# A change to a kernel

A Trainium2 kernel in raw Bass. Each change is traced through the code before it is run; then its result is given, and at the end why.

## The inputs

From the reference program:

~~~python
kernel_name = 'mk_prb_d2_jaxref_r8_03ef42'
~~~

The reference program's inputs, by name, type and shape:

~~~text
L0_attn_x: float32 [4, 1024, 128]
L0_attn_Wq: float32 [128, 128]
L0_attn_Wk: float32 [128, 128]
L0_attn_Wv: float32 [128, 128]
L0_attn_Wo: float32 [128, 128]
L0_attn_bo: float32 [128]
L0_ffn_gate_w: float32 [128, 8]
L0_ffn_gate_b: float32 [8]
L0_ffn_expert_w: float32 [8, 128, 128]
L0_ffn_expert_b: float32 [8, 128]
L1_attn_W_q: float32 [128, 128]
L1_attn_W_k: float32 [128, 128]
L1_attn_W_v: float32 [128, 128]
L1_attn_W_o: float32 [128, 128]
L1_attn_gn_weight: float32 [128]
L1_attn_gn_bias: float32 [128]
L1_ffn_n1_w: float32 [128]
L1_ffn_n2_w: float32 [128]
L1_ffn_wq: float32 [128, 128]
L1_ffn_wk: float32 [128, 128]
L1_ffn_wv: float32 [128, 128]
L1_ffn_wo: float32 [128, 128]
L1_ffn_qn_w: float32 [8]
L1_ffn_kn_w: float32 [8]
L1_ffn_gate_w: float32 [4, 128]
L1_ffn_e0_up: float32 [256, 128]
L1_ffn_e0_down: float32 [128, 256]
L1_ffn_e1_w1: float32 [256, 128]
L1_ffn_e1_w2: float32 [256, 128]
L1_ffn_e1_down: float32 [128, 256]
L1_ffn_e2_l1: float32 [256, 128]
L1_ffn_e2_l2: float32 [256, 256]
L1_ffn_e2_l3: float32 [256, 256]
L1_ffn_e2_l4: float32 [128, 256]
L1_ffn_e3_down: float32 [128, 128]
L1_ffn_e3_up: float32 [256, 128]
L1_ffn_e3_out: float32 [128, 256]
~~~

## The kernel

This version passes the check below. Parts that the changes do not touch are left out, as marked.

~~~python
from contextlib import ExitStack
import numpy as np
import concourse.bass as bass
from concourse import mybir
F32 = mybir.dt.float32
BF16 = mybir.dt.bfloat16
U8 = mybir.dt.uint8
ALU = mybir.AluOpType
ACT = mybir.ActivationFunctionType
AX_X = mybir.AxisListType.X
P = 128
D = 128
# ... lines 13 to 152 left out
class Done:
# ... lines 154 to 160 left out
    def before(self, who, ch):
        return 1 + len(self.events[who]) * ch
def stage_first(nc, c):
# ... lines 164 to 176 left out
    done = Done(nc, "p1_", {
        "pe_a": ["T"], "act_a": ["XT"], "dve_a": ["VAR", "XN"], "pool_a": ["RSTD"],
        "pe_b": ["LG", "Q", "K", "V", "M0", "M1", "WT", "WB", "M2", "M3"],
        "act_b": ["EXP", "QH", "KH", "V", "WT"],
        "dve_b": ["LGT", "LG", "QR", "KR", "WTS", "BASE"],
        "pool_b": ["BASE", "QL", "KL"]})
    at, before = done.at, done.before
# ... lines 184 to 189 left out
    with ph, nc.Block() as block:
        @block.vector
        def _(dve):
# ... lines 193 to 205 left out
            def norm(i, s):
                ch, t0 = 2 * i + s, TB * i + TC * s
                dve.wait_ge(done["pool_a"], at("pool_a", ch, "RSTD"))
                dve.wait_ge(done["pe_a"], before("pe_a", ch))
# ... lines 210 to 216 left out
            def behind(i, s, nxt):
# ... lines 218 to 224 left out
                dve.wait_ge(done["pe_b"], at("pe_b", ch, "LG"))
                gb = tab(c, "gate_b").unsqueeze(1).to_broadcast([P, TC, E0])
                dve.tensor_tensor(lg[:, :, :], c.ps[:, bV, 0:TC * E0].rearrange("p (t e) -> p t e", e=E0), gb,
                                  ALU.add).then_inc(done["dve_b"], 1)
                dve.wait_ge(done["dve_b"], at("dve_b", ch, "LGT"))
                link(dve.tensor_reduce(mx[:, 0, :], lg[:, :, :], AX_X, ALU.max))
                dve.tensor_tensor(lg[:, :, :], lg[:, :, :], bc(0), ALU.subtract).then_inc(done["dve_b"], 1)
                if nxt:
                    statistics(*nxt)
                for n, (a, bank) in enumerate((("QH", bQ), ("KH", bK))):
                    dve.wait_ge(done["act_b"], at("act_b", ch, a))
                    dve.wait_ge(done["pool_b"], before("pool_b", ch))
                    dve.tensor_tensor(rest[:, n, :], c.ps[:, bank, :], parts[:, s, n, 0, :],
                                      ALU.subtract).then_inc(done["dve_b"], 1)
# ... lines 239 to 247 left out
                dve.tensor_tensor(wts[:, :, :], lg[:, :, :], bc(2), ALU.mult).then_inc(done["dve_b"], 1)
                if nxt:
                    norm(*nxt)
                dve.wait_ge(done["pe_b"], at("pe_b", ch, "WB"))
                dve.wait_ge(done["pool_b"], at("pool_b", ch, "BASE"))
                dve.tensor_tensor(mix[:, :, :], c.ps[:, bV, :].rearrange("p (t d) -> p t d", d=D),
                                  c.acc_all[:, bass.ds(t0, TC), :], ALU.add).then_inc(done["dve_b"], 1)
                dve.wait_ge(done["dve_b"], at("dve_b", ch, "BASE"))
                assert links[0] == LINKS
                for j in range(TC):
                    dve.wait_ge(done["pe_b"], at("pe_b", ch, f"M{j}"))
# ... lines 259 to 277 left out
        def _(pool):
# ... lines 279 to 286 left out
            def behind(i, s, nxt):
# ... lines 288 to 293 left out
                for n, src in enumerate(("QR", "KR")):
                    pool.wait_ge(done["dve_b"], at("dve_b", ch, src))
# ... lines 296 to 303 left out
        def _(act):
# ... lines 305 to 307 left out
            def behind(i, s, nxt):
                ch = 2 * i + s
                act.wait_ge(done["dve_b"], at("dve_b", ch, "LG"))
                act.activation(ge[:, :, :], lg[:, :, :], ACT.Exp).then_inc(done["act_b"], 1)
                for n, (k, bank) in enumerate((("Q", bQ), ("K", bK))):
                    act.wait_ge(done["pe_b"], at("pe_b", ch, k))
                    act.wait_ge(stored[s], 16 + 32 * i)
                    act.activation(parts[:, s, n, 0, :], c.ps[:, bank, :], ACT.Copy).then_inc(done["act_b"], 1)
                act.wait_ge(done["pe_b"], at("pe_b", ch, "V"))
# ... lines 317 to 319 left out
                act.wait_ge(done["pe_b"], at("pe_b", ch, "WT"))
# ... lines 321 to 344 left out
        def _(pe):
            tile = lambda j: slice(j * P, (j + 1) * P)
            def turn(i, s):
                ch = 2 * i + s
                pe.wait_ge(done["dve_a"], at("dve_a", ch, "XN"))
                pe.wait_ge(done["act_a"], before("act_a", ch))
# ... lines 351 to 353 left out
            def behind(i, s, nxt):
                ch = 2 * i + s
                b = done["pe_b"]
# ... lines 357 to 367 left out
                pe.wait_ge(done["dve_b"], before("dve_b", ch))
                pe.wait_ge(done["act_b"], before("act_b", ch))
# ... lines 370 to 373 left out
                pe.wait_ge(done["dve_b"], at("dve_b", ch, "LGT"))
# ... lines 375 to 377 left out
                pe.wait_ge(done["dve_b"], at("dve_b", ch, "WTS"))
# ... lines 379 to 394 left out
def stage_attention(nc, c, name, layer, v_all, out_all):
# ... lines 396 to 417 left out
    with ph, nc.Block() as block:
# ... lines 419 to 484 left out
        def _(act):
# ... lines 486 to 494 left out
            def group(n, before):
                for k in range(NE):
                    for hh in range(G):
                        step(n, k, hh)
                        if (k, hh) == (1, 1) and before:
# ... lines 500 to 573 left out
                ins.then_inc(s_filled, 1)
            def scores(n, i, s, k, hh):
                j, q0, w = EXP_STEPS[k]
                if k == 0 and hh == 0:
                    pe.wait_ge(e_rows[s], 16 * 4 * (i + 1))
                pair, a = hh // 2, hh % 2
                rows = slice(ROWS * a, ROWS * (a + 1))
                at = T * pair
                pe.wait_ge(x_taken, 4 * NE * n + 4 * k + hh + 1)
                pe.matmul(c.ps[:, XB + a, 0:w], ke[rows, s, at + P * j:at + P * (j + 1)], qe[rows, s, at + q0:at + q0 + w],
                          start=True, stop=True).then_inc(x_filled, 1)
            def values(n, s, k):
                j, q0, w = EXP_STEPS[k]
                if k == 0:
                    pe.wait_ge(v_staged, n + 1)
                if k in DIAG:
                    pe.wait_ge(masked, len(DIAG) * n + DIAG.index(k) + 1)
                else:
                    pe.wait_ge(x_taken, 2 + 4 * NE * n + 4 * (k + 1))
                half = q0 // CH
                for hh in range(G):
                    ins = pe.matmul(c.ps[32 * hh:32 * hh + 32, OB + half, q0 - CH * half:q0 - CH * half + w],
                                    c.vst[:, s, G * j + hh, :], prob[:, k % 4, hh, 0:w],
                                    start=(j == 0), stop=(j == 4 * half + 3))
                ins.then_inc(pv_done, 1)
            def group(n, i, s, first=False, follow=2):
                todo = ring_uses(n, i, s, first, follow)
                for k in range(NE):
                    mine = [u for u in todo if u[-1] == k]
                    for u in mine[:1]:
                        ring_use(*u)
                    scores(n, i, s, k, 0)
                    scores(n, i, s, k, 1)
                    if k >= 2:
                        if k == 2 and not first:
                            pe.wait_ge(o_read, n)
                        values(n, s, k - 2)
                    elif not first:
                        values(n - 1, 1 - s, NE - 2 + k)
                    scores(n, i, s, k, 2)
                    for u in mine[1:2]:
                        ring_use(*u)
                    scores(n, i, s, k, 3)
                    for u in mine[2:]:
                        ring_use(*u)
            for u in first_uses():
                ring_use(*u)
            group(0, 0, 0, first=True)
            group(1, 0, 1)
            with pe.Fori(1, N // 2 - 1) as i:
                for s in range(2):
                    group(2 * i + s, i, s)
            group(N - 2, N // 2 - 1, 0, follow=1)
            group(N - 1, N // 2 - 1, 1, follow=0)
            for k in (NE - 2, NE - 1):
                values(N - 1, 1, k)
            ring_use(*last_turn())
    c.norms += N
def by_group(ap4, t, n):
    return ap4[:, :, t:t + n, :].rearrange("p g t d -> p t g d")
def stage_between(nc, c):
    ph = ExitStack()
    sb = lambda name, shape, dt=F32: ph.enter_context(nc.sbuf_tensor("p3_" + name, shape, dt))
    sem = lambda name: nc.alloc_semaphore("p3_" + name)
    aos, aoT = sb("aos", [P, TC, D]), sb("aoT", [P, CH])
    stats, mv = sb("stats", [P, TC, 6]), sb("mv", [P, TC, 2])
    var_eps, rstd = sb("var_eps", [P, TC]), sb("rstd", [P, TC])
    ms, r1 = sb("ms", [P, TC]), sb("r1", [P, 2, TC])
    xn, xnT, hT = sb("xn", [P, TC, D]), sb("xnT", [P, 2, CH]), sb("hT", [P, 2, CH])
    rqk = sb("rqk", [P, 2, 2, CH])
    qhead = sb("qhead", [P, 2 * G, CH])
    ktok, vtok = sb("ktok", [P, TC, D]), sb("vtok", [P, TC, D])
    vhead = c.vst[:, :, :, :].rearrange("p s n r -> p (s n r)").rearrange("p (u r) -> p u r", u=TC * NG)
    sc = sb("sc", [P, 4, G * P])
    qk, sq = sb("qk", [P, TC, 2 * D]), sb("sq", [P, TC, 2 * D])
    hs, hr = sb("hs", [P, TC * 2 * H]), sb("hr", [P, TC * 2 * H])
    state, step = sb("state", [P, 2, TC, D]), sb("step", [P, TC, D])
    parts = sb("parts", [P, 2, 3, CH], BF16)
    rest = sb("rest", [P, 2, CH])
    chain_a, chain_b, hs_chain, pool_chain, cleared = (sem(n) for n in ("chain_a", "chain_b", "hs_chain", "pool_chain", "cleared"))
    done = Done(nc, "p3_", {
        "pe_a": ["T_AO", "WO", "T_XN", "RQ", "RK", "KV"], "act_a": ["AOT", "XNT", "HT", "XN1", "QHEAD"],
        "dve_a": ["X1", "VAR", "XN", "MS", "RQ", "RK", "QHEAD", "KTOK"], "pool_a": ["AO", "RSTD", "R1"],
        "pe_b": ["U", "F0", "F1", "F2", "F3", "Y", "TQ", "TK"],
        "act_b": ["V", "F0", "F1", "F2", "F3", "SQRT", "Y", "FQH", "FKH"],
        "dve_b": ["STATE", "HS", "QK", "YSTAT", "FQR", "FKR"],
        "pool_b": ["SQ", "FQL", "FKL"]})
    at, before = done.at, done.before
    scored, masked, valued = sem("scored"), sem("masked"), sem("valued")
    stored = [sem("stored0"), sem("stored1")]
    NR = TC * NG
    with ph, nc.Block() as block:
        @block.gpsimd
        def _(pool):
            for who in done.events:
                pool.sem_inc(done[who], 1)
            pool.sem_inc(scored, 1)
            pool.sem_inc(masked, 2)
            pool.sem_inc(valued, 4)
            for ahead in stored:
                pool.sem_inc(ahead, 16)
            pool.memset(vhead[:, :, :], 0.0).then_inc(cleared, 1)
            def low_parts(ch, n, src):
                pool.wait_ge(done["dve_b"], at("dve_b", ch, src))
                fixed(pool)
                pool.tensor_copy(parts[:, n, 1, :], rest[:, n, :]).then_inc(pool_chain, 1)
                pool.wait_ge(pool_chain, 2 * ch + n + 1)
                pool.tensor_tensor(parts[:, n, 2, :], rest[:, n, :], parts[:, n, 1, :], ALU.subtract).then_inc(done["pool_b"], 1)
            def gather(i, s):
                ch = 2 * i + s
                pool.wait_ge(done["pe_a"], before("pe_a", ch))
                fixed(pool)
                pool.tensor_copy(aos[:, :, :].rearrange("p t (g d) -> p t g d", g=NG),
                                 by_group(c.ao_all[:, bass.ds(NG * i, NG), :, :], TC * s, TC)).then_inc(done["pool_a"], 1)
            def powers(i, s):
                ch = 2 * i + s
                pool.wait_ge(done["dve_a"], at("dve_a", ch, "VAR"))
                pool.tensor_tensor(rstd[:, :], var_eps[:, :], c.neghalf[:, 0:TC], ALU.pow).then_inc(done["pool_a"], 1)
                pool.wait_ge(done["dve_a"], at("dve_a", ch, "MS"))
                pool.tensor_tensor(r1[:, s, :], ms[:, :], c.neghalf[:, 0:TC], ALU.pow).then_inc(done["pool_a"], 1)
            def ahead_all(i, s):
                gather(i, s)
                powers(i, s)
            def behind(i, s, nxt):
                ch = 2 * i + s
                if nxt:
                    gather(*nxt)
                pool.wait_ge(done["act_b"], at("act_b", ch, "F3"))
                pool.tensor_tensor(sq[:, :, :], qk[:, :, :], qk[:, :, :], ALU.mult).then_inc(done["pool_b"], 1)
                if nxt:
                    powers(*nxt)
                low_parts(ch, 0, "FQR")
                low_parts(ch, 1, "FKR")
            in_phases(pool, ahead_all, behind)
        @block.scalar
        def _(act):
            def high_part(ch, n, what):
                act.wait_ge(done["pe_b"], at("pe_b", ch, what))
                act.wait_ge(stored[n], 16 * (1 + ch))
                act.activation(parts[:, n, 0, :], c.ps[:, 2 + n, :], ACT.Copy, scale=col(c, ("qn_w", "kn_w")[n])).then_inc(done["act_b"], 1)
            def turned_outputs(i, s):
                act.wait_ge(done["pe_a"], at("pe_a", 2 * i + s, "T_AO"))
                act.activation(aoT[:, :], c.ps[:, 0, :], ACT.Copy).then_inc(done["act_a"], 1)
            def normed(i, s):
                act.wait_ge(done["pe_a"], at("pe_a", 2 * i + s, "T_XN"))
                act.activation(xnT[:, s, :], c.ps[:, 0, :], ACT.Copy).then_inc(done["act_a"], 1)
                act.activation(hT[:, s, :], c.ps[:, 0, :], ACT.Copy, scale=col(c, "n1_w")).then_inc(done["act_a"], 1)
            def kept(i, s):
                act.activation(c.xn1_all[:, bass.ds(TB * i + TC * s, TC), :], xn[:, :, :], ACT.Copy).then_inc(done["act_a"], 1)
            def heads_of_q(i, s):
                ch = 2 * i + s
                act.wait_ge(scored, 1 + NR * ch)
                act.wait_ge(done["dve_a"], at("dve_a", ch, "RQ"))
                for hh in range(G):
                    ins = act.activation(qhead[:, hh, :], rqk[:, s, 0, :], ACT.Copy, scale=c.head_cols[:, hh:hh + 1])
                ins.then_inc(done["act_a"], 1)
            def ahead_all(i, s):
                turned_outputs(i, s)
                normed(i, s)
                kept(i, s)
                heads_of_q(i, s)
            def behind(i, s, nxt):
                ch = 2 * i + s
                act.wait_ge(valued, 4 + NR * ch)
                act.wait_ge(done["dve_a"], at("dve_a", ch, "KTOK"))
                kv = c.ps[:, 6:8, :].rearrange("p b (t x d) -> p (b t) x d", x=2, d=D)
                for hh in range(G):
                    a = (4 * DH + DH) * hh
                    act.activation(vhead[:, :, a:a + DH].rearrange("p (t g) d -> p t g d", g=NG),
                                   kv[:, :, 1, :].rearrange("p t (g r) -> p t g r", g=NG)[:, :, :, DH * hh:DH * (hh + 1)], ACT.Copy)
                act.activation(vtok[:, :, :], kv[:, :, 1, :], ACT.Copy).then_inc(done["act_b"], 1)
                if nxt:
                    turned_outputs(*nxt)
                act.wait_ge(done["pool_a"], at("pool_a", ch, "R1"))
                for j in range(TC):
                    act.wait_ge(done["pe_b"], at("pe_b", ch, f"F{j}"))
                    act.activation(qk[:, j, :], c.ps[:, 2 + j % 2, 0:2 * D], ACT.Copy, scale=r1[:, s, j:j + 1])
                    t = TC * s + j
                    act.activation(c.v_all[:, bass.ds(NG * i, NG), t:t + 1, :].rearrange("p g o d -> p (g o) d"),
                                   c.ps[:, 2 + j % 2, 2 * D:3 * D].rearrange("p (g d) -> p g d", g=NG), ACT.Copy,
                                   scale=r1[:, s, j:j + 1]).then_inc(done["act_b"], 1)
                if nxt:
                    normed(*nxt)
                act.wait_ge(done["dve_b"], at("dve_b", ch, "HS"))
                act.activation(hr[:, :], hs[:, :], ACT.Sqrt).then_inc(done["act_b"], 1)
                if nxt:
# ... lines 760 to 769 stand in the diff
        def _(dve):
            def residual(i, s):
                ch, t0 = 2 * i + s, TB * i + TC * s
                dve.wait_ge(done["pe_a"], at("pe_a", ch, "WO"))
                dve.tensor_tensor(c.x_all[:, bass.ds(t0, TC), :], c.ps[:, 1, :].rearrange("p (t d) -> p t d", d=D),
                                  c.acc_all[:, bass.ds(t0, TC), :], ALU.add).then_inc(done["dve_a"], 1)
                dve.wait_ge(done["dve_a"], at("dve_a", ch, "X1"))
                fixed(dve)
                for j in range(TC):
                    ins = dve.bn_stats(stats[:, j, :], c.x_all[:, bass.ds(t0 + j, 1), :])
                ins.then_inc(chain_a, 1)
                dve.wait_ge(chain_a, 3 * ch + 1)
                fixed(dve)
                for j in range(TC):
                    ins = dve.bn_aggr(mv[:, j, :], stats[:, j, :])
                ins.then_inc(chain_a, 1)
                dve.wait_ge(chain_a, 3 * ch + 2)
                dve.tensor_scalar(var_eps[:, :], mv[:, :, 1], 1e-5, None, ALU.add).then_inc(done["dve_a"], 1)
            def norm(i, s):
                ch, t0 = 2 * i + s, TB * i + TC * s
                dve.wait_ge(done["pool_a"], at("pool_a", ch, "RSTD"))
                dve.wait_ge(done["act_a"], before("act_a", ch))
                for j in range(TC):
                    ins = dve.tensor_scalar(xn[:, j, :], c.x_all[:, bass.ds(t0 + j, 1), :], mv[:, j, 0:1],
                                            rstd[:, j:j + 1], ALU.subtract, ALU.mult)
                ins.then_inc(done["dve_a"], 1)
                dve.wait_ge(done["dve_a"], at("dve_a", ch, "XN"))
                for j in range(TC):
                    ins = dve.tensor_tensor_reduce(out=c.ps[:, 1, j * D:(j + 1) * D], in0=xn[:, j, :], in1=xn[:, j, :], scale=1.0, scalar=0.0,
                                                   op0=ALU.mult, op1=ALU.add, accum_out=ms[:, j:j + 1])
                ins.then_inc(chain_a, 1)
                dve.wait_ge(chain_a, 3 * ch + 3)
                dve.tensor_scalar(ms[:, :], ms[:, :], 1.0 / D, 1.1920929e-07, ALU.mult, ALU.add).then_inc(done["dve_a"], 1)
            def decays(i, s):
                ch = 2 * i + s
                for n, (k, g) in enumerate((("RQ", "gq"), ("RK", "gk"))):
                    dve.wait_ge(done["pe_a"], at("pe_a", ch, k))
                    dve.tensor_tensor(rqk[:, s, n, :].rearrange("p (t n) -> p t n", n=P),
                                      c.ps[:, 1 - n, :].rearrange("p (t n) -> p t n", n=P),
                                      tab(c, g).unsqueeze(1).to_broadcast([P, TC, P]), ALU.mult).then_inc(done["dve_a"], 1)
                dve.wait_ge(scored, 1 + NR * ch)
                dve.wait_ge(done["dve_a"], at("dve_a", ch, "RQ"))
                for hh in range(G, 2 * G):
                    ins = dve.tensor_scalar(qhead[:, hh, :], rqk[:, s, 0, :], c.head_cols[:, hh:hh + 1], None, ALU.mult)
                ins.then_inc(done["dve_a"], 1)
            def keys(i, s):
                ch = 2 * i + s
                dve.wait_ge(done["pe_a"], at("pe_a", ch, "KV"))
                kv = c.ps[:, 6:8, :].rearrange("p b (t x d) -> p (b t) x d", x=2, d=D)
                dve.tensor_tensor(ktok[:, :, :], kv[:, :, 0, :], tab(c, "gktok").unsqueeze(1).to_broadcast([P, TC, D]),
                                  ALU.mult).then_inc(done["dve_a"], 1)
            def ahead_all(i, s):
                residual(i, s)
                norm(i, s)
                decays(i, s)
                keys(i, s)
            def behind(i, s, nxt):
                ch = 2 * i + s
                def mask(*uses):
                    for u in uses:
                        dve.wait_ge(scored, 1 + NR * ch + u + 1)
                        dve.wait_ge(valued, NR * ch + u + 1)
                        dve.tensor_tensor(sc[:, u % 4, :].rearrange("p (h n) -> p h n", n=P),
                                          c.ps[:, 4 + u % 2, :].rearrange("p (h n) -> p h n", n=P),
                                          tab(c, "tri").unsqueeze(1).to_broadcast([P, G, P]), ALU.mult).then_inc(masked, 1)
                def left(n, what):
                    dve.wait_ge(done["act_b"], at("act_b", ch, what))
                    dve.wait_ge(done["pool_b"], before("pool_b", ch))
                    dve.scalar_tensor_tensor(out=rest[:, n, :], in0=c.ps[:, 2 + n, :], scalar=col(c, ("qn_w", "kn_w")[n]),
                                             in1=parts[:, n, 0, :], op0=ALU.mult, op1=ALU.subtract).then_inc(done["dve_b"], 1)
                mask(0, 1, 2, 3)
                dve.wait_ge(done["pe_b"], at("pe_b", ch, "U"))
                dve.tensor_tensor(step[:, :, :], c.ps[:, 7, :].rearrange("p (t d) -> p t d", d=D),
                                  tab(c, "carry").unsqueeze(1).to_broadcast([P, TC, D]), ALU.mult).then_inc(chain_b, 1)
                for j in range(TC):
                    dve.wait_ge(chain_b, 5 * ch + j + 1)
                    dst = state[:, s, j + 1, :] if j + 1 < TC else state[:, 1 - s, 0, :]
                    if s == 1 and j == TC - 1:
                        fixed(dve)
                        ins = dve.memset(dst, 0.0)
# ... lines 850 to 856 left out
                dve.sem_inc(done["dve_b"], 1)
# ... lines 858 to 871 left out
                dve.reciprocal(hs[:, :], hr[:, :]).then_inc(done["dve_b"], 1)
# ... lines 873 to 875 left out
                dve.tensor_tensor(heads, heads, hr[:, :].unsqueeze(2).to_broadcast([P, TC * 2 * H, DH]),
                                  ALU.mult).then_inc(done["dve_b"], 1)
# ... lines 878 to 880 left out
                dve.wait_ge(done["act_b"], at("act_b", ch, "Y"))
                fixed(dve)
                dve.bn_stats(c.gn_stats[:, bass.ds(ch, 1), :].rearrange("p o k -> p (o k)"), c.ps[:, 6, :]).then_inc(done["dve_b"], 1)
# ... lines 884 to 893 left out
                for n, (dst, what) in enumerate(((c.scr_q[1], "FQL"), (c.scr_k[1], "FKL"))):
                    sp.wait_ge(done["pool_b"], at("pool_b", ch, what))
                    fixed(sp)
                    sp.dma_start(dst[:, :, bass.ds(ch * CH, CH)], parts[:, n, :, :]).then_inc(stored[n], 16)
            store(0)
            store(1)
            for n in range(2):
                sp.wait_ge(stored[n], 16 + 32)
            load_group(sp, c, 1, 0, 0, 0)
            store(2)
            load_group(sp, c, 1, 0, 1, 1)
            with sp.Fori(3, NCH) as ch:
                store(ch)
            for k in range(2):
                sp.wait_ge(stored[k], 16 * (1 + NCH))
        @block.tensor
        def _(pe):
            def each(phase, fn):
                for j in range(TC):
                    ins = fn(j)
                ins.then_inc(done[phase], 1)
            tile = lambda j: slice(j * P, (j + 1) * P)
            ident = tab(c, "ident")
            def turn_outputs(i, s):
                ch = 2 * i + s
                pe.wait_ge(done["pool_a"], at("pool_a", ch, "AO"))
                pe.wait_ge(done["dve_a"], before("dve_a", ch))
                each("pe_a", lambda j: pe.transpose(c.ps[:, 0, tile(j)], aos[:, j, :], ident))
            def project_outputs(i, s):
                ch = 2 * i + s
                pe.wait_ge(done["act_a"], at("act_a", ch, "AOT"))
                each("pe_a", lambda j: pe.matmul(c.ps[:, 1, tile(j)], aoT[:, tile(j)], w_of(c, "a0_o"), start=True, stop=True))
            def turn_normed(i, s):
                pe.wait_ge(done["dve_a"], at("dve_a", 2 * i + s, "XN"))
                each("pe_a", lambda j: pe.transpose(c.ps[:, 0, tile(j)], xn[:, j, :], ident))
            def decayed(i, s):
                ch = 2 * i + s
                pe.wait_ge(done["act_a"], at("act_a", ch, "HT"))
                pe.wait_ge(done["dve_a"], at("dve_a", ch, "MS"))
                for n, w in enumerate(("a1_q", "a1_k")):
                    pe.matmul(c.ps[:, 1 - n, :], w_of(c, w), xnT[:, s, :], start=True, stop=True).then_inc(done["pe_a"], 1)
            def tokens(i, s):
                each("pe_a", lambda j: pe.matmul(c.ps[:, 6 + j // 2, 2 * D * (j % 2):2 * D * (j % 2 + 1)], xnT[:, s, tile(j)],
                                                 w_of(c, "a1_kv"), start=True, stop=True))
            def ahead_all(i, s):
                turn_outputs(i, s)
                project_outputs(i, s)
                turn_normed(i, s)
                decayed(i, s)
                tokens(i, s)
            def behind(i, s, nxt):
                ch = 2 * i + s
                b = done["pe_b"]
                def scores(u):
                    t, g = u // NG, u % NG
                    rows, heads = slice(ROWS * (g // 2), ROWS * (g // 2 + 1)), slice(G * (g % 2), G * (g % 2 + 1))
                    pe.wait_ge(masked, NR * ch + u + 1)
                    pe.matmul(c.ps[:, 4 + u % 2, :].rearrange("p (h n) -> p h n", n=P), rqk[rows, s, 1, tile(t)], qhead[rows, heads, tile(t)],
                              start=True, stop=True).then_inc(scored, 1)
                def values(u):
                    t, g = u // NG, u % NG
                    pe.wait_ge(masked, 2 + NR * ch + u + 1)
                    for hh in range(G):
                        ins = pe.matmul(c.ps[32 * g:32 * (g + 1), 6, tile(t)], vhead[:, u, 32 * hh:32 * (hh + 1)],
                                        sc[:, u % 4, tile(hh)], start=(hh == 0), stop=False)
                    ins.then_inc(valued, 1)
                    if g == NG - 1:
                        if t:
                            pe.wait_ge(chain_b, 5 * ch + 1 + t)
                        ins = pe.matmul(c.ps[:, 6, tile(t)], state[:, s, t, :], rqk[:, s, 0, tile(t)], start=False, stop=True)
                        if t == TC - 1:
                            ins.then_inc(b, 1)
                def ring(*us):
                    for u in us:
                        if u == 1:
                            pe.wait_ge(done["dve_a"], at("dve_a", ch, "QHEAD"))
                        scores(u)
                        if u == 2:
                            pe.wait_ge(done["act_b"], at("act_b", ch, "V"))
                        if u >= 2:
# ... lines 974 to 979 stand in the diff
                pe.wait_ge(done["dve_a"], at("dve_a", ch, "KTOK"))
# ... lines 981 to 988 stand in the diff
                for j in (2, 3):
                    pe.wait_ge(done["act_b"], at("act_b", ch, f"F{j - 2}"))
                    project(j)
                ring(7, 8, 9, 10, 11, 12)
                if nxt:
                    turn_normed(*nxt)
                ring(13, 14)
                if nxt:
                    decayed(*nxt)
                ring(15)
                values(NR - 2)
                values(NR - 1)
                pe.wait_ge(done["dve_b"], at("dve_b", ch, "QK"))
                for n in range(2):
                    each("pe_b", lambda j: pe.transpose(c.ps[:, 2 + n, tile(j)], qk[:, j, n * D:(n + 1) * D], ident))
                if nxt:
                    pe.wait_ge(done["dve_b"], at("dve_b", ch, "YSTAT"))
                    tokens(*nxt)
            pe.wait_ge(c.later_loaded, 16)
            in_phases(pe, ahead_all, behind)
def stage_groupnorm(nc, c):
    ph = ExitStack()
    sb = lambda name, shape, dt=F32: ph.enter_context(nc.sbuf_tensor("g_" + name, shape, dt))
    sem = lambda name: nc.alloc_semaphore("g_" + name)
    mv = sb("mv", [P, B, 2])
    st = sb("st", [P, 6, B])
    summed, chain, squared, var_ready, rstd_ready, scaled = (sem(n) for n in ("summed", "chain", "squared", "var_ready", "rstd_ready", "scaled"))
    DEV, VAR, EPS, RSTD, SCALE, BIAS = range(6)
    with ph, nc.Block() as block:
        @block.tensor
        def _(pe):
            pe.wait_ge(chain, B)
            pe.matmul(c.ps[:, 0, 0:B], tab(c, "head_mean"), mv[:, :, 0], start=True, stop=True).then_inc(summed, 1)
            pe.wait_ge(squared, 1)
            pe.matmul(c.ps[:, 1, 0:B], tab(c, "head_mean"), st[:, VAR, :], start=True, stop=True).then_inc(summed, 1)
        @block.vector
        def _(dve):
            links = [0]
            def link(ins):
                links[0] += 1
                ins.then_inc(chain, 1)
                dve.wait_ge(chain, links[0])
            for b in range(B):
                ins = dve.bn_aggr(mv[:, b, :], c.gn_stats[:, 2 * b:2 * b + 2, :])
                link(ins)
            dve.wait_ge(summed, 1)
            link(dve.tensor_tensor(st[:, DEV, :], mv[:, :, 0], c.ps[:, 0, 0:B], ALU.subtract))
            link(dve.tensor_tensor(st[:, VAR, :], st[:, DEV, :], st[:, DEV, :], ALU.mult))
            dve.tensor_tensor(st[:, VAR, :], st[:, VAR, :], mv[:, :, 1], ALU.add).then_inc(squared, 1)
            dve.wait_ge(summed, 2)
            dve.tensor_scalar(st[:, EPS, :], c.ps[:, 1, 0:B], 1e-5, None, ALU.add).then_inc(var_ready, 1)
            dve.wait_ge(rstd_ready, 1)
            link(dve.tensor_scalar(st[:, SCALE, :], st[:, RSTD, :], col(c, "gn_w"), None, ALU.mult))
            link(dve.tensor_tensor(st[:, BIAS, :], c.ps[:, 0, 0:B], st[:, SCALE, :], ALU.mult))
            dve.tensor_scalar(st[:, BIAS, :], st[:, BIAS, :], -1.0, col(c, "gn_b"), ALU.mult, ALU.add).then_inc(scaled, 1)
        @block.gpsimd
        def _(pool):
            pool.wait_ge(var_ready, 1)
            pool.tensor_tensor(st[:, RSTD, :], st[:, EPS, :], c.neghalf[:, 0:B], ALU.pow).then_inc(rstd_ready, 1)
        @block.scalar
        def _(act):
            act.wait_ge(scaled, 1)
            for b in range(B):
                y = c.yT_all[:, T * b:T * (b + 1)]
                act.activation(y, y, ACT.Identity, scale=st[:, SCALE, b:b + 1], bias=st[:, BIAS, b:b + 1])
def stage_last(nc, c):
    ph = ExitStack()
    sb = lambda name, shape, dt=F32: ph.enter_context(nc.sbuf_tensor("e_" + name, shape, dt))
    sem = lambda name: nc.alloc_semaphore("e_" + name)
    aos, aoT, yT = sb("aos", [P, TC, D]), sb("aoT", [P, CH]), sb("yT", [P, CH])
    x2, x2n = sb("x2", [P, TC, D]), sb("x2n", [P, TC, D])
    base, junk = sb("base", [P, TC, D]), sb("junk", [P, TC, D])
    ms, r2 = sb("ms", [P, TC]), sb("r2", [P, TC])
    xfT = sb("xfT", [P, 2, CH])
    lg0, lg, ex, cnt, cmp, sel = (sb(n, [P, TC, E1]) for n in ("lg0", "lg", "ex", "cnt", "cmp", "sel"))
    good = sb("good", [P, TC, E1], mybir.dt.uint32)
    red, inv = sb("red", [P, TC]), sb("inv", [P, TC])
    wts, acc = sb("wts", [P, 2, TC, E1]), sb("acc", [P, 2, TC, D])
    UPS = [("e2_l1", None, "l1"), ("e3_dn", None, "d3"), ("e0_up", None, "u0"), ("e2_l2", "l1", "l2"), ("e3_up", "d3", "u3"),
           ("e1_w1", None, "a1"), ("e2_l3", "l2", "l3"), ("e1_w2", None, "b1")]
# ... lines 1069 to 1083 left out
    done = Done(nc, "e_", {
        "pe_a": ["T_AO", "WO", "RO", "T_XF", "GATE"], "act_a": ["AOT", "YT", "X2N", "XF", "EXP"],
        "dve_a": ["X2", "BASE", "MS", "LG0", "LG", "WTS"], "pool_a": ["AO", "X2", "R2"]})
    at, before = done.at, done.before
# ... lines 1088 to 1093 left out
    with ph, nc.Block() as block:
        @block.gpsimd
        def _(pool):
# ... lines 1097 to 1103 left out
            def gather(i, s):
                ch, t0 = 2 * i + s, TB * i + TC * s
                pool.wait_ge(done["pe_a"], before("pe_a", ch))
# ... lines 1107 to 1109 left out
                pool.wait_ge(done["dve_a"], before("dve_a", ch))
                pool.wait_ge(done["act_a"], before("act_a", ch))
# ... lines 1112 to 1164 left out
        def _(dve):
            def residuals(i, s):
                ch, t0 = 2 * i + s, TB * i + TC * s
                dve.wait_ge(done["pe_a"], at("pe_a", ch, "WO"))
                dve.wait_ge(done["act_a"], before("act_a", ch))
# ... lines 1170 to 1370 left out
        c.ps = ctx.enter_context(nc.psum_tensor("banks", [P, 8, CH], F32))
# ... lines 1372 to 1427 left out
~~~

## The check

Each version is built for the chip and then run in the instruction-level simulator with its race detector on. The run must end, and the outputs must be finite and agree with the reference within bounds. A version can fail by a data race, a semaphore race, a deadlock, NaN or inf, wrong values, a read of memory that it has not written, or a refusal by the build. The simulator fills memory that was never written with NaN and refuses most reads of bytes that still belong to an earlier tile. The race detector takes semaphore waits and drains, with what follows from them, as order. Queue order serves between TensorE's matmuls and transposes, except in the row-tile case below; on another engine it does not order a compute instruction's write after an earlier compute instruction's read, whatever the distance. It also counts as data races, when nothing orders them, two engines on one PSUM bank and 32-partition quadrant, reads included; two matmuls from different row tiles of one tiling mode into one bank and quadrant; and two Pool instructions in which different Q7 cores both read or both write the same 16 partitions, the cores being counted from each operand's start partition. A wait on an engine's compute instruction covers its earlier compute instructions. Most reads of SBUF or PSUM bytes last written under another tensor's name are refused, padding included.

## Change 1, to the kernel above

~~~diff
--- before.py
+++ after.py
@@ -760,10 +760,10 @@
                     kept(*nxt)
                 act.wait_ge(done["pe_b"], at("pe_b", ch, "Y"))
                 act.activation(c.yT_all[:, bass.ds(CH * ch, CH)], c.ps[:, 6, :], ACT.Copy).then_inc(done["act_b"], 1)
-                if nxt:
-                    heads_of_q(*nxt)
                 high_part(ch, 0, "TQ")
                 high_part(ch, 1, "TK")
+                if nxt:
+                    heads_of_q(*nxt)
             act.wait_ge(cleared, 2)
             in_phases(act, ahead_all, behind)
         @block.vector
@@ -974,6 +974,9 @@
                             values(u - 2)
                 def project(j):
                     pe.matmul(c.ps[:, 2 + j % 2, 0:3 * D], hT[:, s, tile(j)], w_of(c, "f1_qkv"), start=True, stop=True).then_inc(b, 1)
+                pe.wait_ge(done["dve_b"], before("dve_b", ch))
+                project(0)
+                project(1)
                 pe.wait_ge(done["dve_a"], at("dve_a", ch, "RK"))
                 pe.wait_ge(done["act_a"], at("act_a", ch, "QHEAD"))
                 ring(0, 1, 2, 3)
@@ -981,8 +984,6 @@
                 each("pe_b", lambda j: pe.matmul(c.ps[:, 7, tile(j)], ktok[:, j, :], vtok[:, j, :], start=True, stop=True))
                 if nxt:
                     turn_outputs(*nxt)
-                project(0)
-                project(1)
                 ring(4, 5, 6)
                 if nxt:
                     project_outputs(*nxt)
~~~

### Trace

1. The diff, hunk by hunk.
 - ACT, `behind` in `stage_between`: `heads_of_q(*nxt)` moves from before to after `high_part(ch, 0, "TQ")` and `high_part(ch, 1, "TK")`. It touches `qhead[:, 0:G]`, `act_a` (QHEAD), `act_b` (FQH, FKH) and banks 2 and 3.
 - PE, additions: `pe.wait_ge(done["dve_b"], before("dve_b", ch))`, `project(0)` and `project(1)` now open `behind`. They touch banks 2 and 3, `hT[:, s]` and `pe_b`.
 - PE, removal: the two projects leave their place after the U matmuls and `turn_outputs`. No wait leaves with them.

2. Does the ACT move starve anyone? PE needs QHEAD of the next chunk only in its next `behind`. TQ and TK are incremented by PE after `wait_ge(done["dve_b"], at(..., "QK"))`, before any need for that QHEAD. DVE `norm(*nxt)` waits `before("act_a", ch+1)`, which is QHEAD of chunk ch, issued one turn earlier. `heads_of_q` writes neither bank 2 nor bank 3, and its waits on `scored` and RQ are unchanged. The order inside each of `act_a` and `act_b` stays: QHEAD is still last in `act_a`, and FQH, FKH still follow Y. Some DVE lines are left out, but no printed line forms a cycle.

3. Are banks 2 and 3 free at the early `project(0)`? Their last users in chunk ch-1 are ACT `high_part` (reads) and DVE `left` (reads). The new wait covers all six `dve_b` events of ch-1, so FKR is included. `left(1, ...)` waits `act_b` FKH, which follows FQH. Both readers are therefore finished. For ch=0 the threshold is 1, met by the initial `sem_inc`. The `hT` operand was waited for through HT in `decayed`. These accesses are closed by the added wait.

4. Does the early wait hang? FKR of ch-1 depends on FKH, on the `stored` semaphores and on earlier `pool_b`; none of those needs PE work of chunk ch. No hang is visible here.

5. Which count does each PE increment now give? The list is unchanged: `"pe_b": ["U", "F0", "F1", "F2", "F3", "Y", "TQ", "TK"]`. The body of `at` is left out; `before` is 1 + 8·ch, and the passing code increments in list order (U, then `project(0)`), so `at` for U is 2 + 8·ch, F0 is 3 + 8·ch, and F1 is 4 + 8·ch.
 New issue order: F0, F1, U, F2, F3, Y, TQ, TK. For ch=0 the value becomes 2 after F0, 3 after F1, 4 after U.
 - ACT's wait for F0 (3) needs both F0 and F1: safe.
 - ACT's wait for F1 (4) now also needs U: late but safe. U needs act_b V and KTOK, both earlier than it, so no cycle.
 - F2 (5), F3 (6), Y (7) and onward agree with the list.
 - DVE's wait for U (2) is met by F0 alone.

6. Does anything else hold DVE until U is written? The reader is `dve.wait_ge(done["pe_b"], at("pe_b", ch, "U"))` followed by `dve.tensor_tensor(step[:, :, :], c.ps[:, 7, :]...`. Before it stands `mask(0, 1, 2, 3)`. For ch=0, mask 3 waits `scored` ≥ 1+0+3+1 = 5, which is the fourth score, and `valued` ≥ 4, given by the initial 4. PE issues score 3 in `ring(0, 1, 2, 3)`, then `values(1)`, then the KTOK wait, then four matmuls into `c.ps[:, 7, tile(j)]`. Score 3's increment comes before those writes, and no later PE increment is awaited by DVE.
 A middle chunk, ch=5: U's threshold is 42, F0 gives 42 and U gives 44. Mask 3 waits `scored` ≥ 85 and `valued` ≥ 84; the latter is met by 4 + 16·5, the end of chunk 4. The last chunk behaves alike.

7. What follows at bank 7? DVE may read it while PE writes it, on all partitions, or before the write, when it still holds token results from `tokens`. The Trainium skill's PSUM page states that a TensorE write and a VectorE access in one bank and quadrant at once is an error. The detector treats the missing edge as a race. After Pool's initial `sem_inc`, all `pe_b` increments come from PE in order, so the count itself is no semaphore race.

8. Weighing: the ACT move and the new PSUM use of banks 2 and 3 close. The fault is that F0 now meets the wait meant for U, leaving DVE's read of bank 7 unordered with the U matmuls already in chunk 0. Wrong `step` and `state` values would follow, but the detector should meet the unordered pair first. The forecast is a data race.

Verdict before the run: it fails with a data race (chance of passing: 3 in 100).

### Result

The version failed with a data race.

~~~text
PsumBankConflict: PSUM bank conflict (core 0): DVE READ(banks) and the earlier PE WRITE(banks) both use PSUM bank 7, partitions 0-31, and nothing orders them: the earlier instruction is PE instruction #3236 and engine DVE is only synchronized with PE instructions through #3228.
Prior Instruction I-7108 :  PE Matmult out=[dt.float32@banks_set+3968:[[4096, 128], [1, 128]]] in=[dt.float32@p3_vtok_set+384:[[512, 128], [1, 128]], dt.float32@p3_ktok_set+384:[[512, 128], [1, 128]]] start_tensor_calc=True stop_tensor_calc=True tile_size=(128, 128) tile_position=(0, 0)  update:S[p3_pe_b]++1
Current Instruction I-6230 : DVE TensorTensor wait:S[p3_pe_b]>=R[DVE_tmp_6227] out=[dt.float32@p3_step_set:[[512, 128], [1, 512]]] in=[dt.float32@banks_set+3584:[[4096, 128], [1, 512]], dt.float32@tables_set+512:[[1160, 128], [0, 4], [1, 128]]] op=AluOpType.mult  update:S[p3_chain_b]++1
~~~

## Trying a fix

Steps 5 and 6 found it: I-6230, the DVE multiply into `step` gated on `p3_pe_b`, is covered only through PE #3228, while bank 7's writer is #3236. The repair must put U third in the `pe_b` list, which corrects every threshold and keeps the early projects.

~~~diff
--- before.py
+++ after.py
@@ -655,5 +655,5 @@
         "pe_a": ["T_AO", "WO", "T_XN", "RQ", "RK", "KV"], "act_a": ["AOT", "XNT", "HT", "XN1", "QHEAD"],
         "dve_a": ["X1", "VAR", "XN", "MS", "RQ", "RK", "QHEAD", "KTOK"], "pool_a": ["AO", "RSTD", "R1"],
-        "pe_b": ["U", "F0", "F1", "F2", "F3", "Y", "TQ", "TK"],
+        "pe_b": ["F0", "F1", "U", "F2", "F3", "Y", "TQ", "TK"],
         "act_b": ["V", "F0", "F1", "F2", "F3", "SQRT", "Y", "FQH", "FKH"],
         "dve_b": ["STATE", "HS", "QK", "YSTAT", "FQR", "FKR"],
~~~

The thresholds become 2, 3 and 4 plus 8·ch for F0, F1 and U, matching issue order, so DVE's read waits for the last U matmul. ACT's F0 wait no longer covers U, but `qk` was released by TK of the previous chunk. U needs only V and KTOK, so no cycle appears. The early wait on `dve_b` precedes the scores that the next STATE increment needs. Left-out DVE lines are the remaining risk; a pass is likely. Chance of passing: 90 in 100.

The patched version passed the check.

The run confirms that U third in the list orders DVE's read of bank 7; the patched version was not run on a chip. It cures the fault, adds no wait and gives up no part of the change. "The repair must put U third" is too strong: with the old list, a DVE wait for F1's 4 + 8·ch would also do. "U needs only V and KTOK" is false: `ring(0, 1, 2, 3)`, with its RK, QHEAD and `masked` waits, stands before U. The thresholds rest on the left-out body of `at`.

## Why change 1 failed

A wait for at least a count does not tell which increment made up that count, so the threshold that guards an event must not be lower than the count that the event's own increment gives in PE's issue order. That follows from the code; the check's text then makes the unordered PE write and DVE read of one bank a data race. Before the change U was issued first and listed first, so DVE's wait needed U's own increment. The Trainium skill's PSUM page says that on a chip such an overlap raises an error and that the read mostly gets wrong data.

The trace in hindsight. The trace's forecast was right. Step 5 decided it by counting F0 into the wait meant for U, and step 6 showed that `mask(0, 1, 2, 3)` reaches only score 3. Counting back from the last U matmul over four U matmuls and the four of `values(1)` gives score 3 as well, likely the edge through `scored`. Step 4 has one false clause, that nothing behind FKR of ch-1 needs PE work of chunk ch: ACT reaches FKH of ch-1 only after `normed(*nxt)`, which waits for T_XN of chunk ch. PE issues that transpose in its own `behind` of ch-1, before the early wait, so the step's conclusion that the wait does not hang still holds. Recounted for ch=5: threshold 42, U's increment 44, `scored` 85, `valued` 84. Step 5 inferred `at`, whose body is left out, and step 2 rested partly on left-out DVE lines, as it said. The patched version's pass shows in the simulator that the moved `heads_of_q` and the early use of banks 2 and 3, run together, are ordered and do not hang. Step 8's wrong `step` and `state` values were not shown by a run.

To carry over. When instructions that increment a shared counting semaphore are moved past one another, recount each waiter's threshold against the new issue order, including any event list from which the thresholds are computed.
